# A change to a kernel

A Trainium2 kernel in raw Bass. Each change is traced through the code before it is run; then its result is given, and at the end why.

## The inputs

The reference program's inputs, by name, type and shape:

~~~text
x: float32 [1250, 512]
src: int32 [20000]
dst: int32 [20000]
edge_weight: float32 [20000]
node_vec1: float32 [1250, 1]
L0_gnn_W: float32 [512, 512]
L1_gnn_f_w1: float32 [64, 16]
L1_gnn_f_b1: float32 [16]
L1_gnn_f_w2: float32 [16, 16]
L1_gnn_f_b2: float32 [16]
L1_gnn_s1_w: float32 [4, 16, 512]
L1_gnn_s1_b: float32 [4, 512]
L1_gnn_b1_w: float32 [4, 16, 512]
L1_gnn_b1_b: float32 [4, 512]
L1_gnn_wq: float32 [4, 512, 512]
L1_gnn_bq: float32 [4, 512]
L1_gnn_wk: float32 [4, 512, 512]
L1_gnn_bk: float32 [4, 512]
L1_gnn_wv: float32 [4, 512, 512]
L1_gnn_bv: float32 [4, 512]
L1_gnn_wo: float32 [4, 512, 512]
L1_gnn_bo: float32 [4, 512]
L1_gnn_s2_w: float32 [4, 16, 512]
L1_gnn_s2_b: float32 [4, 512]
L1_gnn_b2_w: float32 [4, 16, 512]
L1_gnn_b2_b: float32 [4, 512]
L1_gnn_m_w1: float32 [4, 512, 512]
L1_gnn_m_b1: float32 [4, 512]
L1_gnn_m_w2: float32 [4, 512, 512]
L1_gnn_m_b2: float32 [4, 512]
L2_gnn_eps: float32 [1]
L2_gnn_W1: float32 [512, 512]
L2_gnn_b1: float32 [512]
L2_gnn_gamma1: float32 [512]
L2_gnn_beta1: float32 [512]
L2_gnn_W2: float32 [512, 512]
L2_gnn_b2: float32 [512]
L2_gnn_gamma2: float32 [512]
L2_gnn_beta2: float32 [512]
L3_gnn_Ws: float32 [8, 512, 64]
L3_gnn_Wb: float32 [8, 64]
L3_gnn_a_w: float32 [8, 128]
L3_gnn_a_b: float32 [8]
~~~

## The kernel

This version passes the check below. Parts that the changes do not touch are left out, as marked.

~~~python
from contextlib import ExitStack
import numpy as np
import concourse.bass as bass
from concourse import mybir
ALU = mybir.AluOpType
ACT = mybir.ActivationFunctionType
AX = mybir.AxisListType
F32 = mybir.dt.float32
F32R = mybir.dt.float32r
BF16 = mybir.dt.bfloat16
F16 = mybir.dt.float16
I32 = mybir.dt.int32
NODES, DIM, EDGES = 1250, 512, 20000
TILE = 125
TILES = NODES // TILE
ETILES = EDGES // TILE
SETS = 5
BAND = 32
BANDS = -(-NODES // BAND)
# ... lines 20 to 27 left out
LAYERS1, HEADS1, HDIM1 = 4, 4, 128
COND, FREQS = 16, 32
HEADS3, HDIM3 = 8, 64
# ... lines 31 to 40 left out
def edge_bands(nc, fx, psum, src, dst, weight, count_rows, x):
    with ExitStack() as ctx:
        def sem(name):
            return ctx.enter_context(nc.semaphore(name))
# ... lines 45 to 48 left out
        cols = place("edge_columns", [128, 3, ETILES], F32)
        parts = place("weight_parts", [128, ETILES, 3], BF16)
# ... lines 51 to 66 left out
        row = place("band_span_rows", [1, 6, BANDS], F32)
# ... lines 68 to 73 left out
        turned = sem("edges_turned")
# ... lines 75 to 273 left out
        def _(act):
            act.wait_ge(consts, 3)
            for k in range(SETS):
                nc.scalar.activation(kept[0:1, 0, k:k + 1], ones[0:1, 0:1], ACT.Copy).then_inc(oh_free, 1)
            act.wait_ge(ready, 1)
            def copy_group(q):
                if q >= 2:
                    act.wait_ge(fx.counts_kept[q % 2], 16 * (q // 2))
                for u in range(3):
                    U, n = 3 * q + u, min(4, TILES - 4 * u) * TILE
                    act.wait_ge(turn, U + 1)
                    nc.scalar.activation(kept[:, q % 2, 4 * u * TILE:4 * u * TILE + n], unit(U)[:, 0:n], ACT.Copy).then_inc(unturn, 1)
            for b in range(BANDS):
# ... lines 287 to 289 left out
                nc.scalar.activation(count_src[0:TILE, :, b * BAND:(b + 1) * BAND], view[:, :, 0, :], ACT.Copy).then_inc(band_copied, 1)
# ... lines 291 to 296 left out
SLOT_A_AT = TURNED_AT + 2 * PLANE
SLOT_B_AT = SLOT_A_AT + PLANE
VALUES_AT = SLOT_B_AT + 4 * 5024
WORK_AT = VALUES_AT + TILES * DIM * 4
# ... lines 301 to 343 left out
        self.before = packer(nc, HEADW_AT)("layer_input", [128, TILES, DIM], F32)
# ... lines 345 to 357 left out
def norm_rows(dve, fx, at, out, rows, own, own_value):
    dve.reciprocal(fx.rstd[0:TILE, at:at + 1], fx.std[0:TILE, at:at + 1]).then_inc(own, 1)
    dve.wait_ge(own, own_value)
    return dve.tensor_scalar(out, rows, fx.moments[0:TILE, at, 0:1], fx.rstd[0:TILE, at:at + 1],
                             ALU.subtract, ALU.mult)
# ... lines 363 to 367 left out
def first_layer(nc, fx, psum, log_rows, w0, noise, f_w1, f_b1, f_w2, f_b2, bq, bk, b1):
    with ExitStack() as ctx:
        def sem(name):
            return ctx.enter_context(nc.semaphore(name))
# ... lines 372 to 406 left out
        rstd_own = sem("rstd_step")
# ... lines 408 to 433 left out
        def _(dve):
# ... lines 435 to 464 left out
            for i in range(TILES + 1):
                if i < TILES:
                    row = fx.nodes[0:TILE, i, :]
# ... lines 468 to 472 left out
                if i >= 1:
                    row = fx.nodes[0:TILE, i - 1, :]
# ... lines 475 to 477 left out
        def _(act):
# ... lines 479 to 490 left out
            for c in range(CHUNKS):
                act.wait_ge(sums, c + 1)
                nc.scalar.activation(sum_t[:, c, :], psum[:, (c % 2) * 3 * BANK:(c % 2) * 3 * BANK + NODES],
                                     ACT.Copy).then_inc(sums_ready, 1)
# ... lines 495 to 530 left out
def three(pe, out, left, right, first, last):
    (lh, ll), (rh, rl) = left, right
    pe.matmul(out, lh, rh, start=first, stop=False, skip_group_check=True)
    pe.matmul(out, lh, rl, start=False, stop=False, skip_group_check=True)
    return pe.matmul(out, ll, rh, start=False, stop=last, skip_group_check=True)
def second_layer(nc, fx, psum, spill, count_rows, wq, wk, wv, wo, m1, m2, bv, bo, b2, s1, sb1, t1, tb1, s2, sb2, t2, tb2):
    with ExitStack() as ctx:
        def sem(name):
            return ctx.enter_context(nc.semaphore(name))
        EARLY = 4
        place = packer(nc, TURNED_AT)
        y_h = place("turned_high", [128, CHUNKS, NODES], F32R)
        y_l = place("turned_low", [128, CHUNKS, NODES], F32R)
# ... lines 544 to 546 left out
        attended = packer(nc, SLOT_A_AT)("attended_turned", [128, HEADS1 - 1, NODES], F32)
# ... lines 548 to 553 left out
        v_h = place("values_high", [128, TILES, DIM], BF16)
        v_l = place("values_low", [128, TILES, DIM], BF16)
# ... lines 556 to 562 left out
        pt = place("turned_probability_parts", [128, 2, 2 * TILES, 128], BF16)
        parts = packer(nc, WORK_AT + TILES * DIM * 4)("probability_parts", [128, 2, 2 * TILES, 128], BF16)
        early = packer(nc, HEADW_AT)("early_rows", [128, EARLY, DIM], F32)
        hw = packer(nc, HEADW_AT)("head_weights", [128, 2, 2, CHUNKS, HDIM1], F32R)
        place = packer(nc, CONDS_AT + 5024)
        sw = place("condition_weight_parts", [96, 2, DIM], F32R)
        raw = place("condition_weights", [32, 2, DIM], F32)
        stage = place("weight_stage", [128, 2, DIM], F32)
        pair_y = (y_h, y_l)
        def sem(name):
            return ctx.enter_context(nc.semaphore("L1_" + name))
# ... lines 574 to 579 left out
        w_ready = sem("w_ready")
# ... lines 581 to 589 left out
        rstd_own = sem("rstd_own")
# ... lines 591 to 602 left out
        proj_high = sem("proj_high")
        proj_low = sem("proj_low")
        qk_done = sem("qk_done")
# ... lines 606 to 617 stand in the diff
        att_low = sem("att_low")
        o_prod = sem("o_prod")
        x_biased = sem("x_biased")
# ... lines 621 to 625 left out
        m_prod = sem("m_prod")
        x_done = sem("x_done")
        x2_biased = sem("x2_biased")
# ... lines 629 to 635 stand in the diff
        AFTER = TILES + 2
        HIDDEN_AT = {5: (0,), 6: (1,), 7: (2,), 8: (3,), 9: (4,), 10: (5,), 11: (6, 7), 12: (8,), 13: (9,)}
        PROJECT_AT = {AFTER + TILES: (0,), AFTER + TILES + 1: (1,), AFTER + TILES + 2: (2,), AFTER + TILES + 3: (3, 4, 5)}
        SPILLS = ((0, 4), (4, 8), (8, TILES))
        def bank(n):
            return psum[:, n * BANK:(n + 1) * BANK]
        def cols(t):
            return slice(t * TILE, (t + 1) * TILE)
# ... lines 644 to 649 left out
        def steps_of(bp, more):
            return range(0 if bp >= 0 else AFTER, AFTER + TILES + (more if bp < LAYERS1 - 1 else 0))
        def kept_rows(t):
            return early[0:TILE, t, :] if t < EARLY else fx.nodes[0:TILE, t, :]
# ... lines 654 to 660 stand in the diff
            p = fx.peak[0:TILE, T % 2]
            dve.tensor_tensor_reduce(prob[0:TILE, T % 2, :], scores, fx.count_src[0:TILE, i, 0:NODES], scale, MASKED,
                                     ALU.add, ALU.max, p[:, 0:1]).then_inc(scored, 1)
            dve.wait_ge(scored, T + 1)
            dve.tensor_scalar(p[:, 1:2], p[:, 0:1], MASKED * 1e-5, -1.0, ALU.max, ALU.mult).then_inc(peaked, 1)
# ... lines 666 to 673 stand in the diff
        def _(sp):
            def weight(b, i, src):
                sp.wait_ge(w_ready, 24 * b + i + 1)
# ... lines 677 to 680 left out
            def head_of(w, b, h):
                return w[b:b + 1, :, h * HDIM1:(h + 1) * HDIM1].rearrange("a (c p) n -> p (a c) n", p=128)
            def condition(b, mats, ph):
                if b > 0 or ph == 1:
                    sp.wait_ge(conds_ready, 2 * b + ph)
                for k, (w, bias) in enumerate(mats):
                    sp.dma_start(raw[0:COND, k, :], w[b:b + 1].rearrange("a c n -> (a c) n")).then_inc(raw_loaded, 16)
                    sp.dma_start(raw[COND:COND + 1, k, :], bias[b:b + 1, :]).then_inc(raw_loaded, 16)
# ... lines 689 to 707 left out
            sp.wait_ge(w_ready, 2)
# ... lines 709 to 711 left out
            for b in range(LAYERS1):
                kept = spill[b].rearrange("(t p) d -> p t d", p=TILE)
# ... lines 714 to 723 stand in the diff
                        if h == HEADS1 - 2 and i in (5, 8):
                            weight(b, 12 + (i == 8), rows_of(wo, b, int(i == 8)))
                        if h == 0 and i == 2:
                            condition(b, ((s2, sb2), (t2, tb2)), 1)
                        if h == HEADS1 - 1 and i == 3:
# ... lines 729 to 736 left out
                sp.wait_ge(o_done, 40 * b + 40)
# ... lines 738 to 759 left out
        def _(pool):
            def split(b, i, high, low):
# ... lines 762 to 767 left out
                nc.gpsimd.tensor_tensor(low, st, high.bitcast(F32), ALU.subtract).then_inc(w_ready, 1)
            def condition(b, ph):
                if ph == 1:
                    wait_apart(pool, fx, raw_loaded, 64 * (2 * b + ph + 1))
                    nc.gpsimd.tensor_copy(sw[64:96], raw[:, :, :]).then_inc(cond_own, 1)
                    wait_apart(pool, fx, cond_own, 4 * b + 2 * ph + 1)
                    nc.gpsimd.tensor_copy(sw[0:32], raw[:, :, :]).then_inc(cond_own, 1)
                pool.wait_ge(cond_own, 4 * b + 2 * ph + 2)
                nc.gpsimd.tensor_tensor(sw[32:64], raw[:, :, :], sw[0:32].bitcast(F32), ALU.subtract).then_inc(conds_ready, 1)
# ... lines 777 to 784 stand in the diff
                if b >= 0:
                    for i in range(12, 16):
                        pool.wait_ge(split_high, 24 * b + i + 1)
                        nc.gpsimd.tensor_tensor(wb[1][:, i - 12, :], stage[:, i % 2, :], wb[0][:, i - 12, :].bitcast(F32),
                                                ALU.subtract).then_inc(w_ready, 1)
# ... lines 790 to 818 left out
                if b < LAYERS1:
# ... lines 820 to 831 left out
                    for i in range(TILES + 1):
# ... lines 833 to 836 left out
                        if i >= 1:
                            t = i - 1
                            pool.wait_ge(v_high, 10 * b + t + 1)
                            nc.gpsimd.tensor_tensor(v_l[0:TILE, t, :], vf[0:TILE, t % 2, :], v_h[0:TILE, t, :],
                                                    ALU.subtract).then_inc(v_low, 1)
# ... lines 842 to 853 stand in the diff
                    for k in range(2):
                        i = 6 + 2 * h + k
# ... lines 856 to 859 left out
        def _(pe):
            def modulation(b, ph, t):
# ... lines 862 to 865 left out
                for k in range(2):
                    mm = pe.matmul(bank(k)[0:TILE], fx.cond[:, cols(t)], sw[:, k, :], start=True, stop=True)
                mm.then_inc(mod_ready, 1)
            def turn_rows(b, ph, t):
# ... lines 870 to 873 left out
                for c in range(CHUNKS):
                    mm = pe.transpose(bank(4 * (t % 2) + 2)[:, c * TILE:(c + 1) * TILE], yr[0:TILE, t % 2, c * 128:(c + 1) * 128],
                                      fx.ident[0:TILE, 0:TILE])
                mm.then_inc(y_turned, 1)
            def rows_product(t, n, weights, split=None, attended=None):
                for c in range(CHUNKS):
                    if split is not None:
                        pe.wait_ge(w_ready, split + c + 1)
                    if attended is not None:
                        pe.wait_ge(att_low, attended + c + 1 + (t if c == CHUNKS - 1 else 0))
                    mm = three(pe, bank(n)[0:TILE], [p[:, c, cols(t)] for p in pair_y], [p[:, c, :] for p in weights],
                               c == 0, c == CHUNKS - 1)
                return mm
            def hidden_half(b, k):
                n, half = k // 2, k % 2
                if k == 0:
                    pe.wait_ge(w_ready, 24 * b + 20 + 2)
# ... lines 891 to 894 left out
                for j in (2 * half, 2 * half + 1):
                    for c in range(CHUNKS):
                        mm = three(pe, bank(4 + half)[:, 256 * (j % 2):256 * (j % 2) + 250],
# ... lines 898 to 904 left out
            def second_rows(b, t):
                pe.wait_ge(h_low, 5 * b + t // 2 + 1)
                if t == 0:
                    pe.wait_ge(w_ready, 24 * b + 24 + 2)
                pe.wait_ge(*((residual, 10 * b + 9 + t) if t < 2 else (x_done, 10 * b + 10 + t - 1)))
                rows_product(t, 4 * (t % 2) + 3, wb).then_inc(m_prod, 1)
            def value_rows(b, t):
# ... lines 912 to 914 left out
                elif b > 0:
                    pe.wait_ge(h_rows, 20 * b)
                rows_product(t, 4 + t % 2, wa, 24 * b + 2 if t == 0 else None).then_inc(v_prod, 1)
            def project(b, h, chunks):
                for c in chunks:
                    w, cut = PROJECTIONS[c]
                    a, z = PROJ_CUTS[cut]
                    if c == 0:
                        pe.wait_ge(w_ready, 24 * b + 6 + 2 * h + 2)
                    if h == 0:
# ... lines 925 to 933 stand in the diff
                    mm.then_inc(proj_prod, 1)
            def between(bp):
                for s in steps_of(bp, 4):
# ... lines 937 to 947 left out
                    if bp < LAYERS1 - 1:
                        if 0 <= s - AFTER - 4 < TILES:
                            value_rows(bp + 1, s - AFTER - 4)
                        project(bp + 1, 0, PROJECT_AT.get(s, ()))
            for b in range(LAYERS1):
                between(b - 1)
                def scores(h, i):
# ... lines 955 to 965 stand in the diff
                                   [p[:, a:z] for p in qk[1]], True, True)
# ... lines 967 to 977 stand in the diff
                pe.wait_ge(v_copied, 10 * b + 10)
                for h in range(HEADS1):
                    for i in range(TILES):
# ... lines 981 to 992 stand in the diff
                            weighted(h, i)
                pe.wait_ge(scored, 40 * b + 40)
                pe.wait_ge(o_done, 40 * b + 40)
            between(LAYERS1 - 1)
        @block.scalar
        def _(act):
            def turned_high(b, ph, t):
                act.wait_ge(y_turned, 20 * b + 10 * ph + t + 1)
                nc.scalar.activation(y_h[:, :, cols(t)], bank(4 * (t % 2) + 2)[:, 0:4 * TILE].rearrange("p (c n) -> p c n", c=4),
                                     ACT.Copy).then_inc(y_high, 1)
# ... lines 1003 to 1005 left out
            def normed(b, ph, t):
# ... lines 1007 to 1010 left out
            def condition_high(b):
# ... lines 1012 to 1015 left out
                nc.scalar.activation(sw[64:96], raw[:, :, :], ACT.Copy).then_inc(cond_own, 1)
                nc.scalar.activation(sw[0:32], raw[:, :, :], ACT.Copy).then_inc(cond_own, 1)
            def projected_high(b, h, chunks):
                for c in chunks:
                    w, (a, z) = PROJECTIONS[c][0], PROJ_CUTS[PROJECTIONS[c][1]]
                    wait_apart(act, fx, proj_prod, 24 * b + 6 * h + c + 1)
                    nc.scalar.activation(qk[w][0][:, a:z], bank(projection_bank(h, c))[:, 0:z - a], ACT.Identity,
                                         bias=fx.qkb[:, w, HEADS1 * b + h:HEADS1 * b + h + 1]).then_inc(proj_high, 1)
            def hidden_rows(b, k):
# ... lines 1025 to 1027 left out
                for j in (2 * half, 2 * half + 1):
                    wait_apart(act, fx, h_prod, 10 * b + k + 1)
                    nc.scalar.activation(hidden[:, n % 2, j, :], bank(4 + half)[:, 256 * (j % 2):256 * (j % 2) + 250], ACT.Relu,
                                         bias=fx.qkb[:, 2, CHUNKS * b + j:CHUNKS * b + j + 1]).then_inc(h_rows, 1)
                if half == 1:
                    act.wait_ge(h_rows, 20 * b + 4 * n + 4)
                    nc.scalar.activation(y_h[:, :, 250 * n:250 * n + 250], hidden[:, n % 2], ACT.Copy).then_inc(h_high, 1)
            def between(bp):
# ... lines 1036 to 1038 left out
                for s in steps_of(bp, 5):
                    if norm_at(bp, s):
                        std(*norm_at(bp, s))
                    if norm_at(bp, s - 1):
                        normed(*norm_at(bp, s - 1))
# ... lines 1044 to 1048 left out
                    if b < LAYERS1:
# ... lines 1050 to 1052 left out
                        if 0 <= t < TILES:
# ... lines 1054 to 1056 left out
                            nc.scalar.activation(v_h[0:TILE, t, :], vf[0:TILE, t % 2, :], ACT.Copy).then_inc(v_high, 1)
                        t = s - AFTER - 4
                        if 0 <= t < TILES:
# ... lines 1060 to 1062 left out
                            nc.scalar.activation(vf[0:TILE, t % 2, :], bank(4 + t % 2)[0:TILE], ACT.Copy).then_inc(v_copied, 1)
                        projected_high(b, 0, PROJECT_AT.get(s, ()))
            for b in range(LAYERS1):
# ... lines 1066 to 1068 left out
                def attended_high(c):
                    act.wait_ge(proj_prod, 24 * b + 24)
                    act.wait_ge(o_done, 40 * b + 10 * c + 10)
                    nc.scalar.activation(y_h[:, c, :], attended[:, c, :], ACT.Copy).then_inc(att_high, 1)
                def output_weights_high(i):
                    act.wait_ge(qk_done, 40 * b + 40)
                    act.wait_ge(stage_loaded[i % 2], 16 * (12 * b + i // 2 + 1))
                    nc.scalar.activation(wb[0][:, i - 12, :], stage[:, i % 2, :], ACT.Copy).then_inc(split_high, 1)
                def exponentials(h, i):
                    T = 40 * b + 10 * h + i
                    act.wait_ge(peaked, T + 1)
                    nc.scalar.activation(prob[0:TILE, T % 2, :], prob[0:TILE, T % 2, :], ACT.Exp,
                                         bias=fx.peak[0:TILE, T % 2, 1:2],
# ... lines 1082 to 1100 stand in the diff
                        if i >= 1:
                            high_part(h, i - 1)
# ... lines 1103 to 1117 stand in the diff
                        output_weights_high(13)
                        attend(h, TILES - 3)
                        attend(h, TILES - 2)
# ... lines 1121 to 1125 left out
        def _(dve):
# ... lines 1127 to 1129 left out
            def scale(b, ph, t):
# ... lines 1131 to 1133 left out
                dve.reciprocal(fx.rstd[0:TILE, k], fx.std[0:TILE, k]).then_inc(rstd_own, 1)
                dve.wait_ge(rstd_own, L + 1)
                dve.scalar_tensor_tensor(fx.shift[0:TILE, k], fx.moments[0:TILE, t % 2, 0:1], -1.0, fx.rstd[0:TILE, k],
                                         ALU.mult, ALU.mult).then_inc(shift_ready, 1)
            def finish(b, ph, t):
# ... lines 1139 to 1143 left out
                dve.scalar_tensor_tensor(yr[0:TILE, t % 2, :], bank(0)[0:TILE], 1.0, xn[0:TILE, t % 2, :],
                                         ALU.add, ALU.mult).then_inc(finish_own, 1)
                dve.wait_ge(finish_own, L + 1)
                dve.tensor_tensor(yr[0:TILE, t % 2, :], yr[0:TILE, t % 2, :], bank(1)[0:TILE],
                                  ALU.add).then_inc(y_ready, 1)
            def turned_low(b, ph, t):
                dve.wait_ge(y_high, 20 * b + 10 * ph + t + 1)
                dve.tensor_tensor(y_l[:, :, cols(t)], bank(4 * (t % 2) + 2)[:, 0:4 * TILE].rearrange("p (c n) -> p c n", c=4),
                                  y_h[:, :, cols(t)].bitcast(F32), ALU.subtract).then_inc(y_low, 1)
            dve.memset(fx.peak[0:1, 0, 0:1], 0.0).then_inc(x_done, TILES)
            def projected_low(b, h, chunks):
                for c in chunks:
                    w, (a, z) = PROJECTIONS[c][0], PROJ_CUTS[PROJECTIONS[c][1]]
                    dve.wait_ge(proj_high, 24 * b + 6 * h + c + 1)
                    dve.scalar_tensor_tensor(qk[w][1][:, a:z], bank(projection_bank(h, c))[:, 0:z - a],
                                             fx.qkb[:, w, HEADS1 * b + h:HEADS1 * b + h + 1], qk[w][0][:, a:z].bitcast(F32),
                                             ALU.add, ALU.subtract).then_inc(proj_low, 1)
# ... lines 1161 to 1165 left out
            def between(bp):
                for s in steps_of(bp, 5):
                    if norm_at(bp, s - 2):
                        finish(*norm_at(bp, s - 2))
                    if bp >= 0 and s < TILES:
                        dve.wait_ge(o_prod, 10 * bp + s + 1)
                        dve.wait_ge(x_biased, 10 * bp + s + 1)
                        if s < EARLY:
                            dve.wait_ge(o_done, 40 * bp + 40)
                        dve.tensor_tensor(fx.nodes[0:TILE, s, :], bank(4 * (s % 2) + 3)[0:TILE], kept_rows(s),
                                          ALU.add).then_inc(residual, 1)
                        dve.wait_ge(residual, 10 * bp + s + 1)
                    if bp >= 0 and s >= AFTER and s - AFTER < TILES:
# ... lines 1179 to 1181 left out
                        dve.tensor_tensor(fx.nodes[0:TILE, t, :], bank(4 * (t % 2) + 3)[0:TILE], fx.nodes[0:TILE, t, :],
# ... lines 1183 to 1194 left out
                    if bp < LAYERS1 - 1:
                        projected_low(bp + 1, 0, PROJECT_AT.get(s - 1, ()))
            dve.wait_ge(x_done, TILES)
            for b in range(LAYERS1):
# ... lines 1199 to 1201 left out
                def attended_low(c):
                    dve.wait_ge(att_high, 13 * b + c + 1)
                    dve.tensor_tensor(y_l[:, c, :], attended[:, c, :], y_h[:, c, :].bitcast(F32),
                                      ALU.subtract).then_inc(att_low, 1)
# ... lines 1206 to 1218 stand in the diff
                for h in range(HEADS1):
                    more = h < HEADS1 - 1
                    for i in range(TILES):
# ... lines 1222 to 1225 left out
                        if T >= 2:
                            dve.wait_ge(part_low, T - 1)
# ... lines 1228 to 1246 stand in the diff
            between(LAYERS1 - 1)
def third_layer(nc, fx, lw, psum, count_rows, log_rows, eps, w1, b1, g1, be1, w2, b2, g2, be2, ws, wb, a_w, a_b):
    with ExitStack() as ctx:
        def sem(name):
            return ctx.enter_context(nc.semaphore("L2_" + name))
        before = fx.before
# ... lines 1253 to 1267 left out
        joined, stat_own, var_ready = sem("inputs_joined"), sem("stats_step"), sem("variance_ready")
        std_ready, rstd_own, normed = sem("std_ready"), sem("rstd_step"), sem("nodes_normed")
# ... lines 1270 to 1272 left out
        applied, turned, added = sem("batch_applied"), sem("turned_back"), sem("output_added")
        def region(c):
            return psum[:, (c % 2) * 3 * BANK:(c % 2) * 3 * BANK + NODES]
        def bank(n):
            return psum[:, n * BANK:(n + 1) * BANK]
        block = ctx.enter_context(nc.Block())
        @block.sync
        def _(sp):
# ... lines 1281 to 1290 left out
            sp.dma_start(lw.bias_a[:, :], a_b.rearrange("(a h) -> a h", a=1).broadcast_to([128, HEADS3])).then_inc(last_loaded, 16)
            for k in range(2):
                sp.dma_start(lw.score_rows[:, k, :].rearrange("p (h d) -> p h d", h=HEADS3),
                             a_w[:, k * HDIM3:(k + 1) * HDIM3].unsqueeze(0).broadcast_to([128, HEADS3, HDIM3])).then_inc(last_loaded, 16)
# ... lines 1295 to 1307 left out
        def _(dve):
            for i in range(TILES + 1):
                if i < TILES:
                    row = fx.nodes[0:TILE, i, :]
                    dve.tensor_tensor(row, row, before[0:TILE, i, :], ALU.add).then_inc(joined, 1)
                    dve.wait_ge(joined, i + 1)
# ... lines 1314 to 1322 left out
                if i >= 1:
                    row = fx.nodes[0:TILE, i - 1, :]
                    dve.wait_ge(std_ready, i)
                    norm_rows(dve, fx, (i - 1) % 2, row, row, rstd_own, i).then_inc(normed, 1)
# ... lines 1327 to 1374 left out
            for i in range(TILES + 1):
                if i < TILES:
                    row = fx.nodes[0:TILE, i, :]
                    dve.wait_ge(turned, i + 1)
                    dve.tensor_tensor(row, bank(6 + i % 2)[0:TILE], row, ALU.add).then_inc(added, 1)
                    dve.wait_ge(added, i + 1)
                    norm_stats(dve, fx, i % 2, row, stat_own, TILES + i + 1, var_ready)
                if i >= 1:
                    row = fx.nodes[0:TILE, i - 1, :]
                    dve.wait_ge(std_ready, TILES + i)
                    norm_rows(dve, fx, (i - 1) % 2, row, row, rstd_own, TILES + i).then_inc(normed, 1)
        @block.scalar
        def _(act):
# ... lines 1388 to 1390 left out
            for c in range(CHUNKS):
                act.wait_ge(prod, c + 1)
                nc.scalar.activation(plane[0][:, c, :], region(c), ACT.Copy).then_inc(copied, 1)
# ... lines 1394 to 1412 left out
        def _(pe):
            for c in range(CHUNKS):
                if c >= 2:
                    pe.wait_ge(copied, c - 1)
                for k in range(TILES):
                    if c == 0:
                        pe.wait_ge(normed, k + 1)
# ... lines 1420 to 1437 left out
            for t in range(TILES):
                if t >= 2:
                    pe.wait_ge(added, t - 1)
                for c in range(CHUNKS):
                    mm = pe.transpose(bank(6 + t % 2)[0:TILE, c * 128:(c + 1) * 128], plane[0][:, c, t * TILE:(t + 1) * TILE],
                                      fx.ident[:, :])
                mm.then_inc(turned, 1)
def fourth_layer(nc, fx, lw, psum, out):
    with ExitStack() as ctx:
        def sem(name):
            return ctx.enter_context(nc.semaphore("L3_" + name))
        WAYS, AHEAD, HALF = 2 * HEADS3, 6, TILES // 2
        STEPS, WIDTH = TILES * HEADS3, HDIM3 + 1
        place = packer(nc, LOGS_AT)
        values = place("values_and_ones", [128, TILES, HEADS3, WIDTH], F32)
# ... lines 1453 to 1458 left out
        bend = place("source_bends", [128, TILES, HEADS3], F32)
# ... lines 1460 to 1473 left out
        turned, x_copied, picked, ones_set = sem("nodes_turned"), sem("turned_copied"), sem("selector_ready"), sem("ones_set")
# ... lines 1475 to 1479 left out
        target_spread = sem("target_scores_spread")
        shift_own, shift_ready = sem("shift_step"), sem("shifts_ready")
        piece, piece_copied = sem("spread_pieces"), sem("spread_pieces_copied")
        offset_ready, scored, exped, pv = sem("offsets_ready"), sem("scored"), sem("exped"), sem("weighted")
        out_copied, back = sem("weighted_copied"), sem("weighted_turned_back")
        part_own, parted, joined = sem("part_step"), sem("parts_ready"), sem("nodes_joined")
        stat_own, var_ready, std_ready = sem("stats_step"), sem("variance_ready"), sem("std_ready")
        rstd_own, normed = sem("rstd_step"), sem("normed")
        def bank(n):
            return psum[:, n * BANK:(n + 1) * BANK]
        def cols(t):
            return slice(t * TILE, (t + 1) * TILE)
        def region(n):
# ... lines 1493 to 1498 left out
        def _(sp):
            parts = ((0, HALF), (HALF, TILES - 2), (TILES - 2, TILES))
            for a, z in parts:
                sp.wait_ge(normed, z)
                sp.dma_start(out[a * TILE:z * TILE].rearrange("(t p) d -> p t d", p=TILE),
                             fx.nodes[0:TILE, a:z]).then_inc(stored, 16)
            sp.wait_ge(stored, 16 * len(parts))
        @block.gpsimd
        def _(pool):
            pool.memset(values[:, :, :, HDIM3:WIDTH], 1.0).then_inc(ones_set, 1)
            def join(h, k):
                pool.wait_ge(parted, 2 * h + k + 1)
                at = fx.nodes[0:TILE, k * HALF:(k + 1) * HALF, h * HDIM3:(h + 1) * HDIM3]
                nc.gpsimd.tensor_tensor(at, at, part[0:TILE, k], ALU.add).then_inc(joined, 1)
# ... lines 1513 to 1522 left out
            for k in range(2):
                join(HEADS3 - 1, k)
        @block.vector
        def _(dve):
# ... lines 1527 to 1532 left out
            dve.tensor_copy(bias_col[:, :], bank(2)[0:SPLIT_ROWS, 0:2]).then_inc(bias_ready, 1)
# ... lines 1534 to 1539 left out
            dve.tensor_copy(column[0:TILE, :, HEADS3:WAYS], by_tile[:, :, HEADS3:WAYS]).then_inc(cols_ready, 1)
            dve.tensor_scalar(column[0:TILE, :, 0:HEADS3], by_tile[:, :, 0:HEADS3], 1.0 / BEND3, None, ALU.mult).then_inc(cols_ready, 1)
            dve.wait_ge(cols_ready, 2)
            dve.tensor_scalar(bend[0:TILE], column[0:TILE, :, HEADS3:WAYS], -BEND3, None, ALU.mult).then_inc(cols_ready, 1)
# ... lines 1544 to 1568 left out
            def out_part(h, k):
# ... lines 1570 to 1572 left out
                dve.tensor_scalar(m, view[:, :, HDIM3:WIDTH].rearrange("p t d -> p (t d)"), 1e-30, None, ALU.max).then_inc(part_own, 1)
                dve.wait_ge(part_own, 2 * n + 1)
                dve.reciprocal(v, m).then_inc(part_own, 1)
                dve.wait_ge(part_own, 2 * n + 2)
                if h >= 1:
                    dve.wait_ge(joined, n - 1)
                dve.tensor_tensor(part[0:TILE, k], view[:, :, 0:HDIM3], v.unsqueeze(2).broadcast_to([TILE, HALF, HDIM3]),
                                  ALU.mult).then_inc(parted, 1)
# ... lines 1581 to 1591 left out
            for T in range(STEPS):
# ... lines 1593 to 1600 left out
                if j == TILES - 6 and h < HEADS3 - 1:
# ... lines 1602 to 1605 left out
                if g < HEADS3:
                    for n in range(PEAKS_AT[at], PEAKS_AT[at + 1]):
                        peaks(g, n)
            for k in range(2):
                out_part(HEADS3 - 1, k)
            for i in range(TILES + 1):
                if i < TILES:
                    if i % HALF == 0:
                        dve.wait_ge(joined, 2 * HEADS3 - 1 + i // HALF)
                    norm_stats(dve, fx, i % 2, fx.nodes[0:TILE, i, :], stat_own, i + 1, var_ready)
                if i >= 1:
                    row = fx.nodes[0:TILE, i - 1, :]
                    dve.wait_ge(std_ready, i)
                    norm_rows(dve, fx, (i - 1) % 2, row, row, rstd_own, i).then_inc(normed, 1)
        @block.scalar
        def _(act):
            for t in range(TILES):
                act.wait_ge(turned, t + 1)
                nc.scalar.activation(x_t[:, :, cols(t)], bank(6 + t % 2)[:, 0:4 * TILE].rearrange("p (c n) -> p c n", c=4),
                                     ACT.Copy).then_inc(x_copied, 1)
# ... lines 1626 to 1628 left out
            def shift_turned(h):
                act.wait_ge(piece, 4 * h + 1)
                nc.scalar.activation(shift_t[:, :], bank(7)[0:TILES, 0:TILE], ACT.Copy, scale=UNIT3).then_inc(piece_copied, 1)
            def shift_piece(h, k):
                a, z = PIECES[k]
                act.wait_ge(piece, 4 * h + 2 + k)
                nc.scalar.activation(shifts[0:TILE, h % 2, a:z], bank(7)[0:TILE, 0:z - a], ACT.Copy).then_inc(piece_copied, 1)
            def copy_out(h):
# ... lines 1637 to 1639 left out
                nc.scalar.activation(weighted[0:WIDTH, h % 2, :], region(0)[0:WIDTH], ACT.Copy).then_inc(out_copied, 1)
# ... lines 1641 to 1644 left out
            for T in range(STEPS):
                h, j = T // TILES, T % TILES
                act.wait_ge(scored, T + 1)
                nc.scalar.activation(prob[0:TILE, T % 4, :], prob[0:TILE, T % 4, :], ACT.Exp,
                                     bias=column[0:TILE, j, HEADS3 + h:HEADS3 + h + 1], scale=1.0 / UNIT3).then_inc(exped, 1)
                if j == 0 and h >= 1:
                    copy_out(h - 1)
                if h < HEADS3 - 1:
# ... lines 1653 to 1656 left out
            copy_out(HEADS3 - 1)
# ... lines 1658 to 1661 left out
        def _(pe):
            for t in range(TILES):
# ... lines 1664 to 1668 left out
                mm.then_inc(turned, 1)
            pe.matmul(bank(2)[0:SPLIT_ROWS, 0:2], lw.score_b[0:1, :], fx.ones[0:1, 0:2], start=True, stop=True).then_inc(setup_prod, 1)
# ... lines 1671 to 1682 left out
            def spread_sources(h, k):
# ... lines 1684 to 1686 left out
                pe.matmul(bank(6)[:, 0:z - a], pick[:, HEADS3 + h, :], rows[:, a:z], start=True, stop=True).then_inc(source_spread, 1)
# ... lines 1688 to 1693 left out
            def shift_turned(h):
# ... lines 1695 to 1698 left out
                else:
                    pe.wait_ge(parted, 2 * h - 2)
                pe.wait_ge(shift_ready, h + 1)
                pe.transpose(bank(7)[0:TILES, 0:TILE], shift[0:TILE, h % 2, :], fx.ident[0:TILE, 0:TILE]).then_inc(piece, 1)
# ... lines 1703 to 1709 left out
            def turn_back(h, k):
                pe.wait_ge(out_copied, h + 1)
                if k == 0:
                    pe.wait_ge(piece_copied, 4 * min(h + 2, HEADS3))
                else:
                    pe.wait_ge(parted, 2 * h + 1)
# ... lines 1716 to 1774 left out
    fx = Fixed(nc)
# ... lines 1776 to 1807 left out
~~~

## The check

Each version is built for the chip and then run in the instruction-level simulator with its race detector on. The run must end, and the outputs must be finite and agree with the reference within bounds. A version can fail by a data race, a semaphore race, a deadlock, NaN or inf, wrong values, a read of memory that it has not written, or a refusal by the build. The simulator fills memory that was never written with NaN and refuses most reads of bytes that still belong to an earlier tile.

## Change 1, to the kernel above

~~~diff
--- before.py
+++ after.py
@@ -606,12 +606,11 @@
         scored = sem("scored")
         peaked = sem("peaked")
         exped = sem("exped")
-        mass_own = sem("mass_own")
         inverted = sem("inverted")
-        parts_clear = sem("probability_parts_clear")
         part_high = sem("probability_high")
         part_low = sem("probability_low")
-        turned = [sem(f"probabilities_turned_{k}") for k in range(2)]
+        high_turned = [sem(f"high_turned_{k}") for k in range(2)]
+        low_turned = [sem(f"low_turned_{k}") for k in range(2)]
         pv_done = sem("pv_done")
         o_done = sem("o_done")
         att_high = sem("att_high")
@@ -629,7 +628,7 @@
         counts_loaded = sem("counts_loaded")
         stage_loaded = [stage_w0, stage_w1]
         GROUPS = TILES // 2
-        PROJECTIONS = ((0, 0), (1, 0), (1, 1), (1, 2), (0, 1), (0, 2))
+        PROJECTIONS = ((0, 0), (0, 1), (1, 0), (1, 1), (1, 2), (0, 2))
         PROJ_CUTS = ((0, 500), (500, 1000), (1000, NODES))
         CUT_TILES = (4, 8, TILES)
         STEPS, LAG = TILES * HEADS1, 3
@@ -654,7 +653,11 @@
         def score_bank(h, i):
             return 3 * ((h + i) % 2)
         def projection_bank(h, c):
-            return (3, 7)[c % 2] if h == 0 else score_bank(h, 1) + c % 3
+            if h == 0:
+                return (3, 7)[c % 2]
+            return 7 if c in (0, 1, 5) else score_bank(h, 1) + c - 2
+        def weighted_bank(h, i):
+            return 6 + i % 2 if h == HEADS1 - 1 else 6
         def by_tile(rows):
             return rows.rearrange("p (d n) -> p d n", n=TILE)
         def row_scores(dve, scores, i, T, scale):
@@ -666,8 +669,8 @@
         def row_mass(dve, i, T):
             m = fx.mass[0:TILE, i]
             dve.wait_ge(exped, T + 1)
-            dve.tensor_scalar(m[:, 1:2], m[:, 0:1], 1e-30, None, ALU.max).then_inc(mass_own, 1)
-            dve.wait_ge(mass_own, T + 1)
+            dve.tensor_scalar(m[:, 1:2], m[:, 0:1], 1e-30, None, ALU.max).then_inc(inverted, 1)
+            dve.wait_ge(inverted, 2 * T + 1)
             dve.reciprocal(m[:, 2:3], m[:, 1:2]).then_inc(inverted, 1)
         block = ctx.enter_context(nc.Block())
         @block.sync
@@ -714,10 +717,12 @@
                 for h in range(HEADS1):
                     for i in range(TILES):
                         T = 40 * b + 10 * h + i
-                        sp.wait_ge(part_low, T + 1)
+                        sp.wait_ge(part_high, T + 1)
                         if T >= 2:
                             sp.wait_ge(pv_done, T - 1)
-                        sp.dma_start_transpose(pt[:, T % 2], parts[:, T % 2].rearrange("p d n -> p (d n)")).then_inc(turned[T % 2], 16)
+                        sp.dma_start_transpose(pt[:, T % 2, 0:TILES], parts[:, T % 2, 0:TILES].rearrange("p d n -> p (d n)")).then_inc(high_turned[T % 2], 16)
+                        sp.wait_ge(part_low, T + 1)
+                        sp.dma_start_transpose(pt[:, T % 2, TILES:], parts[:, T % 2, TILES:].rearrange("p d n -> p (d n)")).then_inc(low_turned[T % 2], 16)
                         if h < HEADS1 - 2 and i in (5, 8):
                             k = 8 + 2 * h + (i == 8)
                             weight(b, k, head_of((wq, wk)[k % 2], b, h + 2))
@@ -777,8 +782,8 @@
                 pool.wait_ge(conds_ready, 2 * b + ph + 1)
             for k in range(2):
                 pool.wait_ge(fx.counts_kept[k], 8 * GROUPS0)
-            for k in range(2):
-                pool.memset(raw[:, k, :], 0.0).then_inc(w_ready, 1)
+            pool.memset(raw[:, :, :], 0.0).then_inc(w_ready, 1)
+            pool.memset(parts[:, :, :, :], 0.0).then_inc(w_ready, 1)
             pool.wait_ge(w_ready, 2)
             def between(bp):
                 b = bp
@@ -842,12 +847,8 @@
             for b in range(LAYERS1):
                 between(b - 1)
                 pool.wait_ge(v_low, 10 * b + 10)
-                pool.memset(parts[96:128], 0.0).then_inc(parts_clear, 1)
-                pool.wait_ge(parts_clear, 2 * b + 1)
-                pool.memset(parts[:, :, :, TILE:128], 0.0).then_inc(parts_clear, 1)
                 for h in range(HEADS1 - 1):
                     if h == 1:
-                        pool.wait_ge(parts_clear, 2 * b + 2)
                         pool.wait_ge(mod_ready, 20 * b + 10)
                         pool.wait_ge(w_ready, 24 * b + 2 + 8)
                         condition(b, 1)
@@ -925,9 +926,13 @@
                         pe.wait_ge(y_low, 20 * b + CUT_TILES[cut])
                         pe.wait_ge(*((x_done, 10 * b + 9 + c) if c < 2 else (proj_low, 24 * b + c - 1)))
                     elif c == 0:
+                        pe.wait_ge(proj_low, 24 * b + 6 * h)
+                    elif c == 1:
+                        pe.wait_ge(proj_low, 24 * b + 6 * h + 1)
+                    elif c == 2:
                         pe.wait_ge(scored, 40 * b + 10 * h - 1)
-                    elif c >= 3:
-                        pe.wait_ge(proj_low, 24 * b + 6 * h + c - 2)
+                    elif c == 5:
+                        pe.wait_ge(proj_low, 24 * b + 6 * h + 2)
                     for k in range(CHUNKS):
                         mm = three(pe, bank(projection_bank(h, c))[:, 0:z - a], [hw[:, p, w, k, :] for p in range(2)],
                                    [p[:, k, a:z] for p in pair_y], k == 0, k == CHUNKS - 1)
@@ -955,11 +960,11 @@
                     T = 40 * b + 10 * h + i
                     if i == 0 and h > 0:
                         pe.wait_ge(scored, T)
-                        pe.wait_ge(proj_low, 24 * b + 6 * h + 4)
-                    elif i == 1 and h > 0:
-                        pe.wait_ge(proj_low, 24 * b + 6 * h + 6)
+                        pe.wait_ge(proj_low, 24 * b + 6 * h + 5)
                     elif i >= 2:
                         pe.wait_ge(scored, T - 1)
+                    if i == TILES - 2:
+                        pe.wait_ge(proj_low, 24 * b + 6 * h + 6)
                     for a, z in CUTS:
                         at = BANK * score_bank(h, i)
                         mm = three(pe, psum[0:TILE, at + a:at + z], [p[:, cols(i)] for p in qk[0]],
@@ -967,11 +972,15 @@
                     mm.then_inc(qk_done, 1)
                 def weighted(h, i):
                     T = 40 * b + 10 * h + i
-                    pe.wait_ge(turned[T % 2], 16 * (T // 2 + 1))
-                    if T >= 2:
+                    pe.wait_ge(high_turned[T % 2], 16 * (T // 2 + 1))
+                    pe.wait_ge(low_turned[T % 2], 16 * (T // 2 + 1))
+                    if h == HEADS1 - 1 and i > 0:
                         pe.wait_ge(o_done, T - 1)
+                        pe.wait_ge(proj_low, 24 * b + 24)
+                    elif T >= 1:
+                        pe.wait_ge(o_done, T)
                     for d in range(TILES):
-                        mm = three(pe, bank(6 + T % 2)[:, 0:TILE], [p[0:TILE, d, h * HDIM1:(h + 1) * HDIM1] for p in (v_h, v_l)],
+                        mm = three(pe, bank(weighted_bank(h, i))[:, 0:TILE], [p[0:TILE, d, h * HDIM1:(h + 1) * HDIM1] for p in (v_h, v_l)],
                                    [pt[0:TILE, T % 2, k * TILES + d, 0:TILE] for k in range(2)], d == 0, d == TILES - 1)
                     mm.then_inc(pv_done, 1)
                 pe.wait_ge(proj_low, 24 * b + 6)
@@ -981,12 +990,14 @@
                         scores(h, i)
                         if i >= LAG:
                             weighted(h, i - LAG)
+                        if h < HEADS1 - 1 and i in (5, 8):
+                            project(b, h + 1, (int(i == 8),))
                         if i == 0 and h > 0:
                             weighted(h - 1, TILES - 2)
-                            project(b, h, (4, 5))
+                            project(b, h, (5,))
                             weighted(h - 1, TILES - 1)
                     if h < HEADS1 - 1:
-                        project(b, h + 1, (0, 1, 2, 3))
+                        project(b, h + 1, (2, 3, 4))
                         weighted(h, TILES - 3)
                     else:
                         for i in range(TILES - LAG, TILES):
@@ -1082,19 +1093,18 @@
                                          accum_out=fx.mass[0:TILE, i, 0:1]).then_inc(exped, 1)
                 def high_part(h, i):
                     T = 40 * b + 10 * h + i
-                    act.wait_ge(inverted, T + 1)
+                    act.wait_ge(inverted, 2 * T + 2)
                     if T >= 2:
-                        act.wait_ge(turned[T % 2], 16 * (T // 2))
+                        act.wait_ge(high_turned[T % 2], 16 * (T // 2))
                     nc.scalar.activation(parts[0:TILE, T % 2, 0:TILES, 0:TILE], by_tile(prob[0:TILE, T % 2, :]), ACT.Copy,
                                          scale=fx.mass[0:TILE, i, 2:3]).then_inc(part_high, 1)
                 def attend(h, i):
                     T = 40 * b + 10 * h + i
                     act.wait_ge(pv_done, T + 1)
                     if h < HEADS1 - 1:
-                        nc.scalar.activation(attended[:, h, cols(i)], bank(6 + T % 2)[:, 0:TILE], ACT.Copy).then_inc(o_done, 1)
+                        nc.scalar.activation(attended[:, h, cols(i)], bank(weighted_bank(h, i))[:, 0:TILE], ACT.Copy).then_inc(o_done, 1)
                     else:
-                        nc.scalar.activation(y_h[:, h, cols(i)], bank(6 + T % 2)[:, 0:TILE], ACT.Copy).then_inc(att_high, 1)
-                act.wait_ge(parts_clear, 2 * b + 2)
+                        nc.scalar.activation(y_h[:, h, cols(i)], bank(weighted_bank(h, i))[:, 0:TILE], ACT.Copy).then_inc(att_high, 1)
                 for h in range(HEADS1):
                     more = h < HEADS1 - 1
                     for i in range(TILES):
@@ -1103,15 +1113,17 @@
                         exponentials(h, i)
                         if i >= LAG:
                             attend(h, i - LAG)
+                        if more and i in (6, 9):
+                            projected_high(b, h + 1, (int(i == 9),))
                         if i == 0 and h > 0:
                             attend(h - 1, TILES - 2)
-                            projected_high(b, h, (4, 5))
+                            projected_high(b, h, (5,))
                             attend(h - 1, TILES - 1)
                         if not more and i < HEADS1 - 1:
                             attended_high(i)
                     high_part(h, TILES - 1)
                     if more:
-                        projected_high(b, h + 1, (0, 1, 2, 3))
+                        projected_high(b, h + 1, (2, 3, 4))
                         attend(h, TILES - 3)
                     else:
                         output_weights_high(12)
@@ -1206,13 +1218,15 @@
                 def last_attended_low(i):
                     T = 40 * b + 10 * (HEADS1 - 1) + i
                     dve.wait_ge(att_high, 13 * b + HEADS1 + i)
-                    dve.tensor_tensor(y_l[:, HEADS1 - 1, cols(i)], bank(6 + T % 2)[:, 0:TILE], y_h[:, HEADS1 - 1, cols(i)].bitcast(F32),
+                    dve.tensor_tensor(y_l[:, HEADS1 - 1, cols(i)], bank(weighted_bank(HEADS1 - 1, i))[:, 0:TILE], y_h[:, HEADS1 - 1, cols(i)].bitcast(F32),
                                       ALU.subtract).then_inc(att_low, 1)
                     dve.wait_ge(att_low, 13 * b + HEADS1 + i)
                     dve.sem_inc(o_done, 1)
                 def low_part(h, i):
                     T = 40 * b + 10 * h + i
                     dve.wait_ge(part_high, T + 1)
+                    if T >= 2:
+                        dve.wait_ge(low_turned[T % 2], 16 * (T // 2))
                     dve.scalar_tensor_tensor(parts[0:TILE, T % 2, TILES:2 * TILES, 0:TILE], by_tile(prob[0:TILE, T % 2, :]),
                                              fx.mass[0:TILE, i, 2:3], parts[0:TILE, T % 2, 0:TILES, 0:TILE],
                                              ALU.mult, ALU.subtract).then_inc(part_low, 1)
@@ -1228,19 +1242,21 @@
                         at = BANK * score_bank(h, i)
                         row_scores(dve, psum[0:TILE, at:at + NODES], i, T, HDIM1 ** -0.5)
                         if i == 0 and h > 0:
-                            projected_low(b, h, (4, 5))
+                            projected_low(b, h, (5,))
                         if i >= 1:
                             low_part(h, i - 1)
+                        if more and i == 7:
+                            projected_low(b, h + 1, (0,))
                         if not more and 1 <= i <= HEADS1 - 1:
                             attended_low(i - 1)
                         if not more and i > LAG:
                             last_attended_low(i - LAG - 1)
                     row_mass(dve, TILES - 1, T)
                     if more:
-                        projected_low(b, h + 1, (0,))
+                        projected_low(b, h + 1, (1,))
                     low_part(h, TILES - 1)
                     if more:
-                        projected_low(b, h + 1, (1, 2, 3))
+                        projected_low(b, h + 1, (2, 3, 4))
                     else:
                         for i in range(TILES - LAG - 1, TILES):
                             last_attended_low(i)
~~~

### Trace

1. Hunks in order.
- Semaphores: `mass_own`, `parts_clear` and `turned` go; `high_turned[2]` and `low_turned[2]` arrive.
- `PROJECTIONS` becomes q0, q1, k0, k1, k2, q2.
- `projection_bank` puts c 0, 1, 5 of later heads in bank 7 and c 2 to 4 in a score region; `weighted_bank` is 6, or 6/7 for the last head.
- `row_mass` counts twice per step on `inverted`.
- SP issues two transposes per step.
- Pool clears `raw` in one memset and `parts` once; the per-layer clears of `parts` go.
- PE: new waits in `project`, `scores`, `weighted`; projections 0 and 1 move to i = 5 and 8.
- ACT: new counts in `high_part`, new banks in `attend`, the `parts_clear` wait goes, projections move.
- DVE: `low_part` waits on `low_turned`; projections move.

2. Counts. `w_ready` still starts with two increments, so `24 * b + i + 1` keeps its meaning. `row_mass` at T=0 raises `inverted` to 1, waits for 1, then raises it to 2; `high_part` waits for 2. At T=39 the values are 79 and 80. These agree.

3. Transposes. Each half is [128, 1280] bf16 into [128, 10, 128]. The low half begins 2560 bytes in, a multiple of 32, and the partition count is 128. Both are issued from SP, so they are one stream; the Trainium skill's DMA page warns only about different streams. For slot 0, T=0 brings `high_turned[0]` to 16 and T=2 to 32. `high_part` of T=2 waits for 16 before the second transfer can start, and `low_part` does likewise for `low_turned`. No two transfers in flight share one semaphore.

4. Does `high_part(T)` overwrite the high half while `low_part(T-2)` still reads it? `high_turned` no longer implies `part_low`. Row T's scores come after `dve.wait_ge(part_low, T - 1)`, which means low part T-2 is complete. `scored`, `peaked`, `exped` and `inverted` follow, and `high_part(T)` waits for `inverted`. That chain closes it.

5. `pt` reuse: the high transpose of T waits `pv_done >= T - 1`, so product T-2 has finished; the low transpose is issued behind the same wait. `weighted` waits for both halves.

6. Projection banks. For head 1, c=0 in bank 7 waits for `proj_low` 24b+6; c=1 waits for 24b+7; c=5 for 24b+8. Each earlier user of bank 7 has been read. For c=2, `score_bank(1, 1)` is 0, last used by scores(0, 8); the wait `scored >= 40b+9` covers it. Scores (1,0) use region 3 after `scored >= T`, and `proj_low` +5 frees region 0 for scores (1,1).

7. q and k contents. Rewriting q columns 0 to 499 follows a product issued after scores(h,5); tiles 0 to 3 are already read, since PE matmuls complete in program order. At i=8, tiles 4 to 7 have been read. Scores at i=0 need q0 and all of k, and wait for five chunks; i=8 waits for the sixth. Both are right.

8. Weighted banks. For heads 0 to 2, bank 6 waits for `o_done >= T`, so the previous product has been copied. The last head at i=0 waits the same way; i=1 uses bank 7 with `proj_low >= 24b+24`; i=2 waits for `o_done >= T-1`, so bank 6's i=0 was read by DVE. Across b, `o_done` reaches 40b before T=40b. This holds.

9. A cycle? At i=6, ACT waits for c=0 from PE i=5, which needs weighted(2) and attend(1), both earlier. At i=7, DVE reaches `low_part(6)`, needing `low_turned` of 4, which needs product 2, issued at PE i=5. PE at i=8 needs c=0's low part, done on DVE at i=7. At head change, weighted(7) needs attend(6), ahead of projections 2 to 4 on ACT, and the low part of row 9 needs transpose 7, whose product condition is weighted(5) at i=8. Weights 8 and 9 are loaded during head 0, before head 1's i=5 wait. No cycle appears. In `between`, c=1 now wants eight `y_low` tiles at step AFTER+11, where `value_rows` of tile 7 already reads those columns.

10. Padding of `parts`. Rows and columns 125 to 127 are cleared once and no printed compute writes touch them. Can the first transpose outrun the clear? Pool signals it through `w_ready`, which PE waits on for the first projections, and scores lead to `part_high`. Whether another buffer shares these bytes is left out (lines 544 to 562); only unread corners of `pt` would take such values, though an unordered write there would race.

11. The waits lost with `parts_clear`. Formerly Pool waited `v_low >= 10b+10`, cleared `parts`, and raised `parts_clear`; ACT waited `2 * b + 2` before its first `high_part`. Thus every product behind `part_high` was also behind all ten Pool writes of `v_l`. Now `pool.wait_ge(v_low, 10 * b + 10)` remains, but nothing printed is signalled after it until the head-1 weights.

12. Who orders `v_l` for PE now? `weighted(0,0)` runs at i=3 and reads `p[0:TILE, d, ...] for p in (v_h, v_l)` with d from 0 to 9. PE's waits include `proj_low 24b+6`, `v_copied 10b+10`, `scored`, `high_turned`, `low_turned` and `o_done`. `v_copied` counts ACT's copies into `vf`, which precede `v_high` and then Pool's subtraction. `vf` has two slots, so reuse can at best prove tiles 0 to 7; tiles 8 and 9 have no later copy.

13. Could another path carry it? The first wait on later Pool work is `project(b, 1, (0,))` at i=5, `w_ready >= 24b+10`. By then weighted(0,0), (0,1) and (0,2) have been issued. `proj_low 24b+6` rests on `w_ready` 24b+8, weights 0 to 5, whose place among Pool's value steps is left out. ACT lines 1066 to 1068 and DVE lines 1199 to 1201 are left out too; a `v_low` wait there would restore the order, but none is printed.

14. The finding, then: Pool's write of `v_l[0:TILE, 8:10, :]` and PE's first read of it have no printed chain between them. The engines synchronise only through semaphores, as the Trainium skill's architecture page says. The likely timing puts the Pool write first, so values would probably stay right; the race detector needs no late write. Banks, counts and progress were otherwise sound. The forecast is a data race on `v_l` at the first weighted product of a layer, with a real chance of passing should an unseen line wait for `v_low`.

Verdict before the run: it fails with a data race (chance of passing: 44 in 100).

### Result

The version read memory that it had not written, or went out of bounds.

~~~text
RuntimeError: Attempt to read data for sbuf tensor probability_parts_10879 (id: 88) accessed memory that's potentially conflicting with
  - normed_rows_10874 (line 37, 
~~~

## Trying a fix

The message refuses an access to probability_parts_10879, id 88, because its bytes may still belong to normed_rows_10874; line 37 goes with that second tensor, and there the text is cut. Step 10 left a shared buffer open but judged it harmless to clear once. The change put `pool.memset(parts[:, :, :, :], 0.0)` before `between(b - 1)` and dropped the clears after it. Normalised rows written in `between` then retake the bytes. `high_part` and `low_part` refill only 125 rows and columns, while each transpose reads all 128, padding included. A repair needs the padding cleared per layer, after `between`, and ordered before the transpose. The old place behind `v_low` with `parts_clear` supplies this, and puts the first weighted product behind all writes of `v_l`, the gap of steps 11 to 14. An earlier clear cannot survive.

~~~diff
--- before.py
+++ after.py
@@ -608,4 +608,5 @@
         exped = sem("exped")
         inverted = sem("inverted")
+        parts_clear = sem("probability_parts_clear")
         part_high = sem("probability_high")
         part_low = sem("probability_low")
@@ -783,6 +784,5 @@
             for k in range(2):
                 pool.wait_ge(fx.counts_kept[k], 8 * GROUPS0)
-            pool.memset(raw[:, :, :], 0.0).then_inc(w_ready, 1)
-            pool.memset(parts[:, :, :, :], 0.0).then_inc(w_ready, 1)
+            pool.memset(raw[:, :, :], 0.0).then_inc(w_ready, 2)
             pool.wait_ge(w_ready, 2)
             def between(bp):
@@ -848,6 +848,10 @@
                 between(b - 1)
                 pool.wait_ge(v_low, 10 * b + 10)
+                pool.memset(parts[96:128], 0.0).then_inc(parts_clear, 1)
+                pool.wait_ge(parts_clear, 2 * b + 1)
+                pool.memset(parts[:, :, :, TILE:128], 0.0).then_inc(parts_clear, 1)
                 for h in range(HEADS1 - 1):
                     if h == 1:
+                        pool.wait_ge(parts_clear, 2 * b + 2)
                         pool.wait_ge(mod_ready, 20 * b + 10)
                         pool.wait_ge(w_ready, 24 * b + 2 + 8)
@@ -1106,4 +1110,5 @@
                     else:
                         nc.scalar.activation(y_h[:, h, cols(i)], bank(weighted_bank(h, i))[:, 0:TILE], ACT.Copy).then_inc(att_high, 1)
+                act.wait_ge(parts_clear, 2 * b + 2)
                 for h in range(HEADS1):
                     more = h < HEADS1 - 1
~~~

Each layer clears rows 96 to 127 and columns 125 to 127 after the normalised rows are finished. ACT waits for both clears, and `part_high` carries that order to both transposes. One `raw` clear raising `w_ready` by 2 keeps every weight count. The patch adds one semaphore and no storage. The main risk is a second fault in the moved projections, which depend on unprinted weight waits; the bank and progress checks recounted in the trace favour a pass. Chance of passing: 73 in 100.

The patched version stopped with an error in the simulator.

~~~text
RuntimeError: Attempt to wait on semaphore #120 L3_normed but uncleared and last updated by weights_summed
~~~

### A second try, on top of the first

The first try's cause held: nothing about probability_parts appears now, and the simulator got as far as the fourth layer's semaphores. Its patch fell short by adding a semaphore. Semaphore #120 is waited on as L3_normed, while its last update came from weights_summed and was not cleared. The change itself keeps the number: `mass_own`, `parts_clear` and two of `turned` go, and four turned semaphores come. With `parts_clear` back there is one more, which likely moves L3_normed, created last in its layer, onto an uncleared number. The repair can carry the clear on an existing semaphore. All uses of `inverted` are printed. Pool adds 2 per layer, DVE 80, hence 82 * b. DVE must wait for Pool's two increments before adding its own, or the count could be met by the wrong ones.

~~~diff
--- before.py
+++ after.py
@@ -608,5 +608,4 @@
         exped = sem("exped")
         inverted = sem("inverted")
-        parts_clear = sem("probability_parts_clear")
         part_high = sem("probability_high")
         part_low = sem("probability_low")
@@ -671,6 +670,7 @@
             m = fx.mass[0:TILE, i]
             dve.wait_ge(exped, T + 1)
+            dve.wait_ge(inverted, 2 * T + 2 * (T // 40) + 2)
             dve.tensor_scalar(m[:, 1:2], m[:, 0:1], 1e-30, None, ALU.max).then_inc(inverted, 1)
-            dve.wait_ge(inverted, 2 * T + 1)
+            dve.wait_ge(inverted, 2 * T + 2 * (T // 40) + 3)
             dve.reciprocal(m[:, 2:3], m[:, 1:2]).then_inc(inverted, 1)
         block = ctx.enter_context(nc.Block())
@@ -848,10 +848,10 @@
                 between(b - 1)
                 pool.wait_ge(v_low, 10 * b + 10)
-                pool.memset(parts[96:128], 0.0).then_inc(parts_clear, 1)
-                pool.wait_ge(parts_clear, 2 * b + 1)
-                pool.memset(parts[:, :, :, TILE:128], 0.0).then_inc(parts_clear, 1)
+                pool.memset(parts[96:128], 0.0).then_inc(inverted, 1)
+                pool.wait_ge(inverted, 82 * b + 1)
+                pool.memset(parts[:, :, :, TILE:128], 0.0).then_inc(inverted, 1)
                 for h in range(HEADS1 - 1):
                     if h == 1:
-                        pool.wait_ge(parts_clear, 2 * b + 2)
+                        pool.wait_ge(inverted, 82 * b + 2)
                         pool.wait_ge(mod_ready, 20 * b + 10)
                         pool.wait_ge(w_ready, 24 * b + 2 + 8)
@@ -1098,5 +1098,5 @@
                 def high_part(h, i):
                     T = 40 * b + 10 * h + i
-                    act.wait_ge(inverted, 2 * T + 2)
+                    act.wait_ge(inverted, 2 * T + 2 * b + 4)
                     if T >= 2:
                         act.wait_ge(high_turned[T % 2], 16 * (T // 2))
@@ -1110,5 +1110,4 @@
                     else:
                         nc.scalar.activation(y_h[:, h, cols(i)], bank(weighted_bank(h, i))[:, 0:TILE], ACT.Copy).then_inc(att_high, 1)
-                act.wait_ge(parts_clear, 2 * b + 2)
                 for h in range(HEADS1):
                     more = h < HEADS1 - 1
~~~

The semaphore total returns to that of the kernel that passed. At T=0 Pool brings `inverted` to 2 and DVE to 4; at T=40 Pool brings it from 82 to 84 and DVE to 86, as `high_part` waits. DVE's wait puts both clears ahead of `high_part`, hence of the transposes. The new risk is two engines counting on one semaphore, ordered by that wait, or a fault in a later comparison. Most of the second layer already ran without complaint. Chance of passing: 85 in 100.

The patched version passed the check.

The run confirms the patched version, which was not run on a chip. It cures the stale read: both clears precede every transpose of their layer. Given up is the hoisted clear, a part of the change, and DVE now waits in `row_mass`. One memset of all of `parts` after `v_low` is another form, not tried. That the added semaphore moved `L3_normed`, and that "All uses of `inverted` are printed", were guesses at left-out lines; no run tested a hunk alone.

## Why change 1 failed

The rule comes from the check: the simulator "refuses most reads of bytes that still belong to an earlier tile". Before the change, the clears that stood after `between(b - 1)` in each layer, with the ACT wait for them, protected the transposes.

The second message gives another rule: a semaphore number that an earlier semaphore left raised must be cleared before a new semaphore that reuses it is waited on.

On a chip (not run) the printed code shows no harm from this read: padding lands in columns or partitions 125 to 127 of `pt`, and `weighted` reads `pt[0:TILE, T % 2, ..., 0:TILE]`. Only the checker objects.

The trace in hindsight. Step 10 went wrong. It stated that the padding was "cleared once and no printed compute writes touch them", named the possible sharing, then set it aside because the corners of `pt` go unread. It saw that the transpose would carry such values into `pt`, but did not count the transpose's own read of the padding as one that the check judges.

The printed code gave the warning. `parts` has its own packer, at `WORK_AT + TILES * DIM * 4`, and the passing kernel repeated both clears inside `for b in range(LAYERS1)`. A clear done once would do if nothing else wrote those bytes. The removed block needed that question. Where `normed_rows` is placed and written is left out; that it shares the bytes comes from the message.

Steps 11 to 14 named a lost order on `v_l`. No run confirmed it. The patched version does not have it: Pool waits for `v_low`, then raises `inverted` twice, and DVE waits for that in `row_mass`, upstream of `high_part` and so of every `weighted`.

To carry over. When a per-layer clear of a padded, overlaid buffer is hoisted out of the loop, list what each layer writes over those bytes, and test every full-width read, a DMA transpose included, against the part rewritten since.
